# A change to a kernel

A Trainium2 kernel in Tile for eight cores. Each change is traced through the code before it is run; then its result is given, and at the end why.

## The inputs

From the reference program:

~~~python
kernel_name = 'mk_sandwich_d2_jaxref_r8_72d48a'
~~~

The reference program's inputs, by name, type and shape, before any split over the cores:

~~~text
L0_attn_x: bfloat16 [8, 512, 128]
L0_attn_ln1_w: bfloat16 [6, 128]
L0_attn_ln1_b: bfloat16 [6, 128]
L0_attn_wq: bfloat16 [6, 128, 128]
L0_attn_wk: bfloat16 [6, 128, 128]
L0_attn_wv: bfloat16 [6, 128, 128]
L0_attn_wo: bfloat16 [6, 128, 128]
L0_attn_bo: bfloat16 [6, 128]
L0_attn_ln2_w: bfloat16 [6, 128]
L0_attn_ln2_b: bfloat16 [6, 128]
L0_attn_w1: bfloat16 [6, 128, 512]
L0_attn_w2: bfloat16 [6, 512, 128]
L0_ffn_W_fc: bfloat16 [512, 128]
L0_ffn_W_proj: bfloat16 [128, 512]
L1_attn_Win: bfloat16 [128, 128]
L1_attn_bin_: bfloat16 [128]
L1_attn_A_log: bfloat16 [128, 64]
L1_attn_B: bfloat16 [128, 64]
L1_attn_C: bfloat16 [128, 64]
L1_attn_Dp: bfloat16 [128]
L1_attn_dt: bfloat16 [128]
L1_attn_Wout: bfloat16 [128, 128]
L1_attn_bout: bfloat16 [128]
L1_ffn_W_r: bfloat16 [128, 128]
L1_ffn_W_k: bfloat16 [128, 128]
L1_ffn_W_v: bfloat16 [128, 128]
L1_ffn_mu_r: bfloat16 [128]
L1_ffn_mu_k: bfloat16 [128]
~~~

## The kernel

This version passes the check below. Parts that the changes do not touch are left out, as marked.

~~~python
import math
import numpy as np
import ml_dtypes
import concourse.bass as bass
import concourse.tile as tile
from concourse import mybir
F = mybir.ActivationFunctionType
A = mybir.AluOpType
AX = mybir.AxisListType
BF = mybir.dt.bfloat16
# ... lines 11 to 16 stand in the diff
def input_shard_spec():
    return {
        "L0_attn_x": (SH, None, None),
        "L1_attn_A_log": (SH, None),
        "L1_attn_B": (SH, None),
        "L1_attn_C": (SH, None),
        "L1_attn_Dp": (SH,),
        "L1_attn_dt": (SH,),
    }
def _spike_thresholds():
    def count(y):
        m, c = 0.0, 0
        for _ in range(5):
# ... lines 30 to 33 left out
    for k in range(1, 6):
        lo, hi = 0.0, 4.0
        for _ in range(80):
            mid = 0.5 * (lo + hi)
            lo, hi = (lo, mid) if count(mid) >= k else (mid, hi)
        th.append(hi)
    return th
def _consts():
# ... lines 42 to 45 left out
    small = np.concatenate([eye, cen, blk, 0.5 * cen, np.kron(np.eye(8), np.ones((16, 1)))], axis=1).astype(bf)
# ... lines 47 to 51 left out
    fwd = np.stack([np.cos(ang), np.sin(ang)], axis=1).reshape(128, 2 * 4 * 512).astype(bf)
# ... lines 53 to 55 left out
    inv = (np.stack([np.cos(ang2), np.sin(ang2)], axis=1) / 512).reshape(128, 2 * 4 * 512).astype(bf)
    return small, fwd, inv
def kernel(tc, ins, outs):
# ... lines 59 to 64 left out
    H2 = range(2)
    with (
        tc.sbuf_pool(name="cst", bufs=1) as cst,
        tc.sbuf_pool(name="wrk", bufs=2) as wrk,
        tc.psum_pool(name="ps", bufs=1) as ps,
        nc.allow_low_precision(reason="bf16 branches"),
        nc.allow_non_contiguous_dma("weights"),
    ):
        V, S, G, T = nc.vector, nc.scalar, nc.gpsimd, nc.tensor
        def mm(out, lhsT, rhs, start=True, stop=True, **k):
            return T.matmul(out, lhsT, rhs, start=start, stop=stop, skip_group_check=True, **k)
        def bank(name, dt=F32, w=512):
            return ps.tile([128, w], dt, name=name, tag="w", bufs=5)
        def bgbank(name, dt=F32, w=512):
            return ps.tile([128, w], dt, name=name, tag="bg", bufs=1)
        def flat(ap):
            return ap.rearrange("p a b -> p (a b)")
# ... lines 82 to 84 left out
        x0 = cst.tile([128, 4, 128], BF, name="x0")
# ... lines 86 to 88 left out
        I, C, BLK, CH, HB = small[:, 0:128], small[:, 128:256], small[:, 256:384], small[:, 384:512], small[:, 512:520]
        rowsA = cst.tile([12, 128], BF, name="rowsA")
        rowsB = cst.tile([22, 128], BF, name="rowsB")
        wqkv = cst.tile([128, 6, 3, 128], BF, name="wqkv")
        wo2 = cst.tile([128, 6, 5, 128], BF, name="wo2")
        w1 = cst.tile([128, 6, 512], BF, name="w1")
# ... lines 95 to 113 left out
        binr = cst.tile([1, 128], BF, name="binr")
        D(binr[:], ins["L1_attn_bin_"][:].unsqueeze(0))
        dpr = cst.tile([1, 16], BF, name="dpr")
        D(dpr[:], ins["L1_attn_Dp"][:].unsqueeze(0))
        ssm = cst.tile([8, 3, 2, 64], BF, name="ssm")
# ... lines 119 to 122 left out
        fcw = cst.tile([128, 4, 128], BF, name="fcw")
        D(fcw[:], ins["L0_ffn_W_fc"].rearrange("(b f) c -> f b c", b=4))
        pjw = cst.tile([128, 512], BF, name="pjw")
        D(pjw[:], ins["L0_ffn_W_proj"][:, :])
        sq5 = cst.tile([128, 5, 128], BF, name="sq5")
        for k, n in enumerate(("L1_attn_Win", "L1_attn_Wout", "L1_ffn_W_r", "L1_ffn_W_k", "L1_ffn_W_v")):
            D(sq5[:, k], ins[n][:, :])
        fwd = cst.tile([128, 2, 4, 512], BF, name="fwd")
        D(fwd[:].rearrange("p a b c -> p (a b c)"), fwd_d[:, :])
# ... lines 132 to 137 left out
        eps = const("eps", 1e-5)
        eps25 = const("eps25", 25e-5)
        eps4 = const("eps4", 4e-5)
        oc = const("oc", 1.0 / 128, BF)
        o1 = const("o1", 1.0, BF, 128)
        nth = cst.tile([128, 5], F32, name="nth")
        for k in range(5):
            V.memset(nth[:, k:k + 1], -float(TH[k]))
        bs = cst.tile([128, 4, 6], F32, name="bs")
# ... lines 147 to 150 left out
        for h in H2:
            sl = slice(2 * h, 2 * h + 2)
            for t in (2 * h, 2 * h + 1):
                V.bn_stats(bs[:, t, :], x0[:, t, :])
            for t in (2 * h, 2 * h + 1):
                V.bn_aggr(mv[:, t, :], bs[:, t, :])
            S.activation(lv0[:, sl], mv[:, sl, 1], F.Ln, bias=eps[:, 0:1])
            S.activation(rs0[:, sl], lv0[:, sl], F.Exp, scale=-0.5)
        Ir = cst.tile([128, 128], F32R, name="Ir")
        V.tensor_copy(Ir[:], I)
        for t in range(4):
            V.tensor_scalar(h0[:, t, :], x0[:, t, :], mv[:, t, 0:1], rs0[:, t:t + 1], op0=A.subtract, op1=A.mult)
        Z = [ps.tile([128, 512], F32, name=f"Z{h}", tag="Z", bufs=2) for h in H2]
        def enter():
            for h in H2:
                for t in range(2):
                    mm(Z[h][:, t * 128:t * 128 + 128], h0[:, 2 * h + t, :], Ir[:], start=t == 0)
        enter()
        ZA = [z[:, 0:256] for z in Z]
        def columns(rows, n, name):
            p = bgbank(name + "_p", BF, 1024)
            T.transpose(p[:, 0:n], rows[:], I[0:n, 0:n])
            v = cst.tile([128, n], F32, name=name)
            V.tensor_copy(v[:], p[:, 0:n])
            b = cst.tile([128, n], BF, name=name + "b")
            V.tensor_copy(b[:], p[:, 0:n])
            return v, b
        vA, vAb = columns(rowsA, 12, "vA")
        last = [None]
# ... lines 180 to 243 stand in the diff
                while k >= 1:
                    dst = tr[:, :, at:at + k]
# ... lines 246 to 295 stand in the diff
                    kT = bank("kT")
                    mm(kT[:, 0:256], wf[:, 1, :], xs[h])
                    V.tensor_reduce(km[:, h:h + 1], kT[:, 0:256], axis=AX.X, op=A.max, negate=True)
                V.tensor_tensor(km[:, 2:3], km[:, 0:1], km[:, 1:2], op=A.min)
# ... lines 300 to 521 stand in the diff
                    hp = bank("hp2")
                    mm(hp[:, 0:256], fcT[:, b * 128:b * 128 + 128], z)
# ... lines 524 to 530 stand in the diff
            for h in H2:
                for b in range(4):
                    mm(yp[h][:, 0:256], pjT[:, b * 128:b * 128 + 128], h2s[h][b][:], start=b == 0, stop=b == 3)
            for k in range(5):
                for h in H2:
                    sk = wrk.tile([128, 256], BF, name="sk", tag=f"sk{h}", bufs=3)
                    if h == 0:
                        V.tensor_scalar(sk[:], yp[h][:, 0:256], float(TH[k]), None, op0=A.is_gt)
# ... lines 539 to 549 stand in the diff
                for t in range(2):
                    mm(up[:, t * 128:t * 128 + 128], z[:, t * 128:t * 128 + 128], winT, start=t == 0)
                V.tensor_tensor(u[:, 2 * h:2 * h + 2], up[:, 0:256].rearrange("p (a b) -> p a b", a=2), binb[:].unsqueeze(1).to_broadcast([128, 2, 128]), op=A.add)
            ufs = [bank("uf") for g in H2]
            for g in H2:
                for fb in range(2):
                    for cs in range(2):
                        at = (2 * fb + cs) * 128
                        for t in range(4):
                            f0 = (2 * g + fb) * 128
                            mm(ufs[g][:, at:at + 128], fwd[:, cs, t, f0:f0 + 128], u[:, t, :], start=t == 0 and fb == 0 and cs == 0)
            yts = [bank("yt") for h in H2]
            for g in H2:
                p = ufs[g]
                us = wrk.tile([128, 2, 2, 128], BF, name="us")
                S.activation(us[:].rearrange("p a b c -> p (a b c)"), p[:], F.Copy)
                pa = wrk.tile([128, 2, 2, 128], BF, name="pa")
                pb = wrk.tile([128, 2, 2, 128], BF, name="pb")
                V.tensor_tensor(pa[:], us[:], KRR[:, 2 * g:2 * g + 2], op=A.mult)
                V.tensor_tensor(pb[:], us[:], KII[:, 2 * g:2 * g + 2], op=A.mult)
                yr = wrk.tile([128, 2, 128], BF, name="yr")
                yi = wrk.tile([128, 2, 128], BF, name="yi")
                V.tensor_tensor(yr[:], pa[:, :, 0], pb[:, :, 1], op=A.subtract)
                V.tensor_tensor(yi[:], pa[:, :, 1], pb[:, :, 0], op=A.add)
                for cs, y in ((0, yr), (1, yi)):
# ... lines 575 to 591 stand in the diff
            (ra, rb), (ka, kb) = mixes
            bsb, rps, ovs, st = [None, None], [None, None], [None, None], [None, None]
            for h in (1, 0):
                fo = bgbank("fo")
                for t in range(2):
                    dst = fo[:, t * 128:t * 128 + 128]
                    mm(dst, I, x0[:, 2 * h + t, :], start=t == 0)
                    for tk in (t1, t2, t3):
                        mm(dst, tk[h][:, t * 128:t * 128 + 128], Ir[:], start=False)
                b_ = wrk.tile([128, 256], F32, name="bsb", tag=f"bsb{h}")
                S.activation(b_[:], fo[:, 0:256], F.Copy)
                bsb[h] = b_
            for h in (1, 0):
                rp, kp = bank("rp"), bank("kp")
# ... lines 606 to 618 left out
                S.activation(kr[:], kp[:, 0:256], F.Relu)
                V.tensor_tensor(k2[:], kr[:], kr[:], op=A.mult)
                rg = wrk.tile([128, 256], F32, name="rg", tag=f"rg{h}")
                last[0] = S.activation(rg[:], rp[:, 0:256], F.Tanh, scale=0.5)
                vv = bank("vv")
                for t in range(2):
                    mm(vv[:, t * 128:t * 128 + 128], k2[:, t * 128:t * 128 + 128], wvT, start=t == 0)
                ov = wrk.tile([128, 2, 128], F32, name="ov", tag=f"ov{h}")
                V.scalar_tensor_tensor(flat(ov[:]), rg[:], 1.0, vv[:, 0:256], op0=A.add, op1=A.mult)
                ovs[h] = ov
            table("natural_log_exp_and_others")
            for h in (1, 0):
# ... lines 631 to 638 left out
                S.activation(l_[:], m2[:, :, 1], F.Ln, bias=eps4[:, 0:1])
                r_ = wrk.tile([128, 2], F32, name="r4", tag=f"r4{h}")
                S.activation(r_[:], l_[:], F.Exp, scale=-0.5)
                t4 = wrk.tile([128, 2, 128], F32, name="t4", tag=f"t4{h}")
                for t in range(2):
                    V.tensor_scalar(t4[:, t, :], ov[:, t, :], m2[:, t, 0:1], r_[:, t:t + 1], op0=A.subtract, op1=A.mult)
                V.tensor_tensor(mine[h][:], flat(t4[:]), bsb[h][:], op=A.add)
# ... lines 646 to 654 left out
        with tc.collective(replica_groups=GROUP, shared_outs=[every[1][:], every[0][:]], sems=2) as cc:
            n_ = [cc.remote_dma_broadcast_einops(every[h][:], mine[h][:], remote_sem=cc.sems[h], repeat="R p f -> S p R f") for h in (1, 0)]
# ... lines 657 to 660 left out
~~~

## The check

Each version is built for the chip and then run in the instruction-level simulator with its race detector on. The run must end, and the outputs must be finite and agree with the reference within bounds. A version can fail by a data race, a semaphore race, a deadlock, NaN or inf, wrong values, a read of memory that it has not written, or a refusal by the build. The simulator fills memory that was never written with NaN and refuses most reads of bytes that still belong to an earlier tile. Tile gives a tile its slot at its first write; tiles of one tag take their slots in the order in which the code first writes them, while other ready work may be reordered; a deadlock over slots is found when the kernel is built.

## Change 1, to the kernel above

~~~diff
--- before.py
+++ after.py
@@ -11,6 +11,7 @@
 F32 = mybir.dt.float32
 F32R = mybir.dt.float32r
 DEPTH = 6
+FILLS = (4, 2, 2)
 NLIM, QLIM = 70.0, 12.0
 GROUP = [list(range(8))]
 SH = ("core_a", "core_b", "hbm")
@@ -180,64 +181,64 @@
         def table(name):
             ld = S.preload_act_table_set(name)
             tc.add_manual_dep(ld.ins, last[0].ins.name, mybir.DependencyInfo(mybir.DependencyClass.NoSync, mybir.DependencyReason.DATA))
-        def ln(h, src, cb=None, out=None, fine=False, e=eps):
-            cp = wrk.tile([128, 256], F32 if fine else BF, name="cp", tag=f"cp{h}{fine}")
-            sq = wrk.tile([128, 256], BF, name="sq", tag=f"sq{h}")
-            def copy():
+        def fill(n):
+            if n:
+                spare = bank("spare")
+                for _ in range(n):
+                    mm(spare[:, 0:128], I, C)
+        def lns(srcs, cb=None, outs_=(None, None), fine=False, e=eps, slot=lambda n: None, fills=(0, 0, 0)):
+            cp, sq, r, lv, rs, res = [], [], [], [], [], []
+            for h in H2:
+                sq.append(wrk.tile([128, 256], BF, name="sq", tag=f"sq{h}"))
+                S.activation(sq[h][:], srcs[h], F.Square, bias=0.0 if cb is None else cb)
+            for h in H2:
+                cp.append(wrk.tile([128, 256], F32 if fine else BF, name="cp", tag=f"cp{h}{fine}"))
                 if cb is None:
-                    V.tensor_copy(cp[:], src)
+                    V.tensor_copy(cp[h][:], srcs[h])
                 else:
-                    V.tensor_scalar(cp[:], src, cb, None, op0=A.add)
-            if True:
-                S.activation(sq[:], src, F.Square, bias=0.0 if cb is None else cb)
-                copy()
-            else:
-                copy()
-                V.tensor_tensor(sq[:], cp[:], cp[:], op=A.mult)
-            r = bank("lnr")
-            for t in range(2):
-                mm(r[:, 256 + t:257 + t], sq[:, t * 128:t * 128 + 128], oc[:])
-            spare = bank("spare")
-            for _ in range(6):
-                mm(spare[:, 0:128], I, sq[:, 0:128])
-            lv = wrk.tile([128, 2], F32, name="lv", tag=f"lv{h}")
-            S.activation(lv[:], r[:, 256:258], F.Ln, bias=e[:, 0:1])
-            rs = wrk.tile([128, 2], F32R if fine else BF, name="rs", tag=f"rs{h}{fine}")
-            last[0] = S.activation(rs[:], lv[:], F.Exp, scale=-0.5)
-            for t in range(2):
-                mm(r[:, t * 128:t * 128 + 128], rs[:, t:t + 1].to_broadcast([128, 128]), Ir[:] if fine else I)
-            if out is None:
-                out = wrk.tile([128, 256], F32R if fine else BF, name="xn", tag=f"xn{h}{fine}")[:]
-            a, b = cp[:], r[:, 0:256]
-            if len(out.shape) == 3:
-                a, b = (v.rearrange("p (a b) -> p a b", a=2) for v in (a, b))
-            V.tensor_tensor(out, a, b, op=A.mult)
-            return out
+                    V.tensor_scalar(cp[h][:], srcs[h], cb, None, op0=A.add)
+            slot("p")
+            slot("d")
+            for h in H2:
+                fill(fills[h])
+                r.append(bank("lnr"))
+                for t in range(2):
+                    mm(r[h][:, 256 + t:257 + t], sq[h][:, t * 128:t * 128 + 128], oc[:])
+            fill(fills[2])
+            for h in H2:
+                lv.append(wrk.tile([128, 2], F32, name="lv", tag=f"lv{h}"))
+                S.activation(lv[h][:], r[h][:, 256:258], F.Ln, bias=e[:, 0:1])
+                rs.append(wrk.tile([128, 2], F32R if fine else BF, name="rs", tag=f"rs{h}{fine}"))
+                last[0] = S.activation(rs[h][:], lv[h][:], F.Exp, scale=-0.5)
+            slot("a")
+            for h in H2:
+                for t in range(2):
+                    mm(r[h][:, t * 128:t * 128 + 128], rs[h][:, t:t + 1].to_broadcast([128, 128]), Ir[:] if fine else I)
+                o = outs_[h]
+                if o is None:
+                    o = wrk.tile([128, 256], F32R if fine else BF, name="xn", tag=f"xn{h}{fine}")[:]
+                a, b = cp[h][:], r[h][:, 0:256]
+                if len(o.shape) == 3:
+                    a, b = (v.rearrange("p (a b) -> p a b", a=2) for v in (a, b))
+                V.tensor_tensor(o, a, b, op=A.mult)
+                res.append(o)
+            return res
         If = cst.tile([128, 128], F32, name="If")
         G.tensor_copy(If[:], I)
-        bqs = cst.tile([128, 6, 4], F32, name="bqs")
-        def prep_a(i):
-            wf = cst.tile([128, 3, 128], BF, name=f"wf{i}")
+        bqs = cst.tile([128, 6, 2], F32, name="bqs")
+        P = [{} for _ in range(DEPTH)]
+        def prep_pool(i):
+            d = P[i]
             E = V if i == 0 else G
-            E.tensor_scalar(flat(wf[:]), flat(wqkv[:, i]), vA[:, i:i + 1], 1.0, op0=A.mult, op1=A.mult)
-            pb = bgbank("pq")
-            mm(pb[:, 0:1], wqkv[:, i, 0, :], vAb[:, 6 + i:7 + i])
-            mm(pb[:, 1:2], wqkv[:, i, 2, :], vAb[:, 6 + i:7 + i])
-            sqw = wrk.tile([128, 256], BF, name="sqw")
-            G.tensor_tensor(sqw[:], flat(wf[:])[:, 0:256], flat(wf[:])[:, 0:256], op=A.mult)
-            bq = bqs[:, i, :]
-            V.tensor_copy(bq[:, 0:2], pb[:, 0:2])
-            return dict(wf=wf, bq=bq, sqw=sqw)
-        def prep_b(i, d, cb):
-            E = V if i == 0 else G
-            l2w, l2b, bo = vBs[0][:, i:i + 1], vBs[1][:, 6 + i:7 + i], vBs[1][:, 12 + i:13 + i]
+            l2w = vBs[0][:, i:i + 1]
+            if i:
+                prep_wf(i)
             woc = cst.tile([128, 5, 128], BF, name=f"woc{i}")
             smm = wrk.tile([128, 5], F32, name="smm")
             if i == 0:
                 sm = wrk.tile([128, 5], F32, name="sm")
                 V.tensor_reduce(sm[:], wo2[:, i], axis=AX.X, op=A.add)
                 V.tensor_scalar(smm[:], sm[:], 1.0 / 128, None, op0=A.mult)
-                V.tensor_tensor(woc[:], wo2[:, i], smm[:].unsqueeze(2).to_broadcast([128, 5, 128]), op=A.subtract)
             else:
                 tr = wrk.tile([128, 5, 128], F32, name="tr")
                 src, k, at = wo2[:, i], 64, 0
@@ -246,50 +247,72 @@
                     G.tensor_tensor(dst, src[:, :, 0:k], src[:, :, k:2 * k], op=A.add)
                     src, at, k = dst, at + k, k // 2
                 G.tensor_scalar(smm[:].unsqueeze(2), src, 1.0 / 128, 1.0, op0=A.mult, op1=A.mult)
-                G.tensor_tensor(woc[:], wo2[:, i], smm[:].unsqueeze(2).to_broadcast([128, 5, 128]), op=A.subtract)
+            E.tensor_tensor(woc[:], wo2[:, i], smm[:].unsqueeze(2).to_broadcast([128, 5, 128]), op=A.subtract)
             w1f = cst.tile([128, 512], BF, name=f"w1f{i}")
             E.tensor_scalar(w1f[:], w1[:, i], l2w, 0.99, op0=A.mult, op1=A.mult)
-            pb = bgbank("pb")
-            for k in range(2):
-                mm(pb[:, 10 + k:11 + k], d["sqw"][:, k * 128:k * 128 + 128], o1[:, 0:1])
-            V.tensor_copy(d["bq"][:, 2:4], pb[:, 10:12])
+            d.update(woc=woc, w1f=w1f)
+        def prep_wf(i):
+            wf = cst.tile([128, 3, 128], BF, name=f"wf{i}")
+            (V if i == 0 else G).tensor_scalar(flat(wf[:]), flat(wqkv[:, i]), vA[:, i:i + 1], 1.0, op0=A.mult, op1=A.mult)
+            P[i]["wf"] = wf
+        def u1(i):
+            pb = P[i]["pb"] = bank("pq")
+            for k, w in enumerate((0, 2)):
+                mm(pb[:, k:k + 1], wqkv[:, i, w, :], vAb[:, 6 + i:7 + i], start=k == 0)
             for b in range(4):
-                mm(pb[:, b:b + 1], w1[:, i, b * 128:b * 128 + 128], l2b)
+                mm(pb[:, 2 + b:3 + b], w1[:, i, b * 128:b * 128 + 128], vBs[1][:, 6 + i:7 + i], start=False)
+        def u2(i):
+            pb = P[i].pop("pb")
+            V.tensor_copy(bqs[:, i], pb[:, 0:2])
             b1 = cst.tile([128, 4], F32, name=f"b1{i}")
-            V.tensor_scalar(b1[:], pb[:, 0:4], 0.99, None, op0=A.mult)
-            bb = wrk.tile([128, 5], BF, name="bb")
-            V.tensor_copy(bb[:, 0:4], pb[:, 0:4])
-            V.tensor_copy(bb[:, 4:5], d["bq"][:, 1:2])
-            mm(pb[:, 8:9], woc[:, 0, :], bb[:, 4:5], stop=False)
-            mm(pb[:, 8:9], C, bo, start=False)
+            V.tensor_scalar(b1[:], pb[:, 2:6], 0.99, None, op0=A.mult)
+            bb = cst.tile([128, 5], BF, name=f"bb{i}")
+            V.tensor_copy(bb[:], pb[:, 1:6])
+            P[i].update(bq=bqs[:, i], b1=b1, bb=bb)
+        def u3(i):
+            pl, bb, woc = P["bg"], P[i]["bb"], P[i]["woc"]
+            mm(pl[:, 256:257], woc[:, 0, :], bb[:, 0:1], start=False)
+            mm(pl[:, 256:257], C, vBs[1][:, 12 + i:13 + i], start=False)
             for b in range(4):
-                mm(pb[:, 9:10], woc[:, 1 + b, :], bb[:, b:b + 1], start=b == 0, stop=b == 3)
+                mm(pl[:, 257:258], woc[:, 1 + b, :], bb[:, 1 + b:2 + b], start=False)
+        def u4(i):
+            pl = P["bg"]
             cbs = cst.tile([128, 2], F32, name=f"cbs{i}")
-            if cb is None:
-                V.tensor_copy(cbs[:, 0:1], pb[:, 8:9])
+            if i == 0:
+                V.tensor_copy(cbs[:, 0:1], pl[:, 256:257])
             else:
-                V.tensor_tensor(cbs[:, 0:1], pb[:, 8:9], cb, op=A.add)
-            V.scalar_tensor_tensor(cbs[:, 1:2], pb[:, 9:10], 0.01, cbs[:, 0:1], op0=A.mult, op1=A.add)
-            pt = bgbank("pt", BF, 1024)
+                V.tensor_tensor(cbs[:, 0:1], pl[:, 256:257], P[i - 1]["cf"], op=A.add)
+            V.scalar_tensor_tensor(cbs[:, 1:2], pl[:, 257:258], 0.01, cbs[:, 0:1], op0=A.mult, op1=A.add)
+            P[i].update(ca=cbs[:, 0:1], cf=cbs[:, 1:2])
+        def u5(i):
+            pt = P[i]["pt"] = bgbank("pt", BF, 1024)
             for b in range(4):
                 T.transpose(pt[:, b * 128:b * 128 + 128], w1[:, i, b * 128:b * 128 + 128], I)
-            w1t = wrk.tile([128, 512], BF, name="w1t")
-            S.activation(w1t[:], pt[:, 0:512], F.Copy)
-            pl = bgbank("pl")
+        def u6(i):
+            w1t = P[i]["w1t"] = cst.tile([128, 512], BF, name=f"w1t{i}")
+            S.activation(w1t[:], P[i].pop("pt")[:, 0:512], F.Copy)
+        def u7(i):
             for b in range(4):
-                mm(pl[:, 0:128], w1t[:, b * 128:b * 128 + 128], woc[:, 1 + b, :], start=b == 0, stop=b == 3)
-            lin = cst.tile([128, 128], BF, name=f"lin{i}")
-            V.tensor_scalar(lin[:], pl[:, 0:128], l2w, 0.01, op0=A.mult, op1=A.mult)
-            d.update(w1f=w1f, woc=woc, b1=b1, lin=lin, ca=cbs[:, 0:1], cf=cbs[:, 1:2])
-        P = [prep_a(0)]
+                mm(P["bg"][:, 0:128], P[i]["w1t"][:, b * 128:b * 128 + 128], P[i]["woc"][:, 1 + b, :], start=b == 0)
+        def u8(i):
+            lin = P[i]["lin"] = cst.tile([128, 128], BF, name=f"lin{i}")
+            V.tensor_scalar(lin[:], P["bg"][:, 0:128], vBs[0][:, i:i + 1], 0.01, op0=A.mult, op1=A.mult)
+        P = dict(enumerate(P))
+        prep_wf(0)
         vs = [cst.tile([128, 2, 128], BF, name=f"vs{h}") for h in H2]
         vBs = []
-        def layer(i, safe=False, between=None):
+        plan = {}
+        def layer(i, safe=False, fills=FILLS):
+            def at(where):
+                def go(eng=""):
+                    if not safe:
+                        for f in plan.pop((i, where + eng), ()):
+                            f()
+                return go
             d = P[i]
             wf = d["wf"]
             cb = P[i - 1]["cf"] if i else None
-            kq, vp, ek, eq = [], [], [], []
-            xs = [ln(h, ZA[h], cb) for h in H2]
+            xs = lns(ZA, cb, slot=at("ln1"), fills=fills)
             if safe:
                 km = wrk.tile([128, 3], F32, name="km")
                 for h in H2:
@@ -300,222 +323,309 @@
                 dk = wrk.tile([128, 128], BF, name="dk")
                 V.tensor_scalar(dk[:], I, km[:, 2:3], None, op0=A.mult)
                 dq = wrk.tile([128, 128], BF, name="dq")
-                V.tensor_scalar(dq[:], I, d["bq"][:, 0:1], None, op0=A.mult)
-            for h in H2:
-                x = xs[h]
-                q, v = bank("kq"), bank("vp")
-                kq.append(q), vp.append(v)
-                e1 = wrk.tile([128, 256], BF, name="eq", tag=f"eq{h}")
-                e2 = wrk.tile([128, 256], BF, name="ek", tag=f"ek{h}")
-                eq.append(e1), ek.append(e2)
-                def qside():
-                    mm(q[:, 256:512], wf[:, 0, :], x, start=h == 0)
+                V.tensor_scalar(dq[:], I, bqs[:, i, 0:1], None, op0=A.mult)
+            kq, vp, ek, eq = [], [], [], []
+            for h in H2:
+                kq.append(bank("kq"))
+                vp.append(bank("vp"))
+                eq.append(wrk.tile([128, 256], BF, name="eq", tag=f"eq{h}"))
+                ek.append(wrk.tile([128, 256], BF, name="ek", tag=f"ek{h}"))
+                q, x = kq[h], xs[h]
+                mm(q[:, 256:512], wf[:, 0, :], x)
+                for t in range(2):
+                    mm(q[:, t * 128:t * 128 + 128], x[:, t * 128:t * 128 + 128], wf[:, 1, :], start=False)
                     if safe:
-                        qt = bank("qt")
-                        for t in range(2):
-                            mm(qt[:, t * 128:t * 128 + 128], x[:, t * 128:t * 128 + 128], wf[:, 0, :], start=t == 0)
-                            mm(qt[:, t * 128:t * 128 + 128], o1[:], dq[:], start=False)
-                        nm = wrk.tile([128, 16], F32, name="nm")
-                        V.tensor_reduce(nm[:], qt[:, 0:256].rearrange("p (a b) -> p a b", b=16), axis=AX.X, op=A.max, negate=True)
-                        nme = wrk.tile([128, 16, 16], BF, name="nme")
-                        V.tensor_copy(nme[:], nm[:].unsqueeze(2).to_broadcast([128, 16, 16]))
-                        for t in range(2):
-                            mm(q[:, 256 + t * 128:384 + t * 128], flat(nme[:, 8 * t:8 * t + 8, :]), I, start=False)
-                    return lambda: S.activation(e1[:], q[:, 256:512], F.Exp, bias=d["bq"][:, 0:1])
-                def kside():
+                        mm(q[:, t * 128:t * 128 + 128], o1[:], dk[:], start=False)
+                if safe:
+                    qt = bank("qt")
                     for t in range(2):
-                        mm(q[:, t * 128:t * 128 + 128], x[:, t * 128:t * 128 + 128], wf[:, 1, :], start=h == 1 and t == 0)
-                        if safe:
-                            mm(q[:, t * 128:t * 128 + 128], o1[:], dk[:], start=False)
-                    return lambda: S.activation(e2[:], q[:, 0:256], F.Exp)
-                order = (qside, kside) if h == 0 else (kside, qside)
-                acts = [f() for f in order]
-                for a in acts:
-                    a()
-                for t in range(2):
-                    mm(v[:, t * 128:t * 128 + 128], x[:, t * 128:t * 128 + 128], wf[:, 2, :], start=t == 0)
-                V.tensor_copy(flat(vs[h][:]), v[:, 0:256])
-            if between is not None:
-                between()
+                        mm(qt[:, t * 128:t * 128 + 128], x[:, t * 128:t * 128 + 128], wf[:, 0, :], start=t == 0)
+                        mm(qt[:, t * 128:t * 128 + 128], o1[:], dq[:], start=False)
+                    nm = wrk.tile([128, 16], F32, name="nm")
+                    V.tensor_reduce(nm[:], qt[:, 0:256].rearrange("p (a b) -> p a b", b=16), axis=AX.X, op=A.max, negate=True)
+                    nme = wrk.tile([128, 16, 16], BF, name="nme")
+                    V.tensor_copy(nme[:], nm[:].unsqueeze(2).to_broadcast([128, 16, 16]))
+                    for t in range(2):
+                        mm(q[:, 256 + t * 128:384 + t * 128], flat(nme[:, 8 * t:8 * t + 8, :]), I, start=False)
+                for t in range(2):
+                    mm(vp[h][:, t * 128:t * 128 + 128], x[:, t * 128:t * 128 + 128], wf[:, 2, :], start=t == 0)
+            at("mid")("d")
+            for h in H2:
+                S.activation(eq[h][:], kq[h][:, 256:512], F.Exp, bias=bqs[:, i, 0:1])
+                S.activation(ek[h][:], kq[h][:, 0:256], F.Exp)
+                V.tensor_copy(flat(vs[h][:]), vp[h][:, 0:256])
+            def sums(h):
+                for t in range(2):
+                    mm(vp[h][:, 256 + 8 * t:264 + 8 * t], eq[h][:, t * 128:t * 128 + 128], HB, start=t == 0)
+            def spread(h):
+                for t in range(2):
+                    mm(vp[h][:, t * 128:t * 128 + 128], flat(x_[h][:, 8 * t:8 * t + 8, :]), I, start=False)
             cx = bank("cx")
-            for h in H2:
+            def context(h):
                 for t in range(2):
                     mm(cx[:, 0:128], vs[h][:, t, :], ek[h][:, t * 128:t * 128 + 128], start=h == 0 and t == 0)
-            for h in H2:
                 for t in range(2):
                     mm(cx[:, 128:129], ek[h][:, t * 128:t * 128 + 128], o1[:, 0:1], start=False)
+            sums(0)
+            at("mid")("p")
+            context(0)
+            sums(1)
+            context(1)
+            x_ = []
+            for h in H2:
+                r_ = wrk.tile([128, 16], F32, name="rq", tag=f"rq{h}")
+                V.reciprocal(r_[:], vp[h][:, 256:272])
+                x_.append(wrk.tile([128, 16, 16], BF, name="rse", tag=f"rse{h}"))
+                V.tensor_copy(x_[h][:], r_[:].unsqueeze(2).to_broadcast([128, 16, 16]))
             cm = wrk.tile([128, 128], BF, name="cm")
             V.tensor_tensor(cm[:], cx[:, 0:128], BLK, op=A.mult)
             rk = wrk.tile([128, 1], F32, name="rk")
             V.reciprocal(rk[:], cx[:, 128:129])
+            spread(0)
+            spread(1)
             mm(cx[:, 256:384], cm[:], d["woc"][:, 0, :], start=False)
             M = wrk.tile([128, 128], BF, name="M")
-            V.tensor_scalar(M[:], cx[:, 256:384], rk[:, 0:1], 1.0, op0=A.mult, op1=A.mult)
-            for h in H2:
-                for t in range(2):
-                    mm(vp[h][:, 256 + 8 * t:264 + 8 * t], eq[h][:, t * 128:t * 128 + 128], HB, start=t == 0)
-                r_ = wrk.tile([128, 16], F32, name="rq", tag=f"rq{h}")
-                V.reciprocal(r_[:], vp[h][:, 256:272])
-                x_ = wrk.tile([128, 16, 16], BF, name="rse", tag=f"rse{h}")
-                V.tensor_copy(x_[:], r_[:].unsqueeze(2).to_broadcast([128, 16, 16]))
-                for t in range(2):
-                    mm(vp[h][:, t * 128:t * 128 + 128], flat(x_[:, 8 * t:8 * t + 8, :]), I, start=False)
+            S.activation(M[:], cx[:, 256:384], F.Copy, scale=rk[:, 0:1])
+            for h in H2:
                 n_ = wrk.tile([128, 256], BF, name="qn", tag=f"qn{h}")
                 V.tensor_tensor(n_[:], eq[h][:], vp[h][:, 0:256], op=A.mult)
                 mm(ZA[h], M[:], n_[:], start=False)
-            xs = [ln(h, ZA[h], d["ca"]) for h in H2]
-            for h in H2:
-                x = xs[h]
-                hss = []
-                for b in range(4):
-                    hp = bank("hp")
-                    mm(hp[:, 0:256], d["w1f"][:, b * 128:b * 128 + 128], x)
-                    hs = wrk.tile([128, 256], BF, name="hs", tag=f"hs{h}", bufs=4)
-                    if b == 1 or (b == 3 and h == 0):
-                        V.tensor_scalar(hs[:], hp[:, 0:256], d["b1"][:, b:b + 1], 0.0, op0=A.add, op1=A.max)
-                    else:
-                        S.activation(hs[:], hp[:, 0:256], F.Relu, bias=d["b1"][:, b:b + 1])
-                    hss.append(hs)
-                mm(ZA[h], d["lin"][:], x, start=False)
-                for b in range(4):
-                    mm(ZA[h], d["woc"][:, 1 + b, :], hss[b][:], start=False)
-        def first():
-            vBs.extend(columns(rowsB, 22, "vB"))
-            prep_b(0, P[0], None)
-        def late():
-            def transposed(src, n, name, dt=BF):
-                p = bgbank(name + "_p", BF, 1024)
+            xs = lns(ZA, d["ca"], slot=at("ln2"), fills=fills)
+            hss = [[], []]
+            def hidden(h, b):
+                hp = bank("hp")
+                mm(hp[:, 0:256], d["w1f"][:, b * 128:b * 128 + 128], xs[h])
+                hs = wrk.tile([128, 256], BF, name="hs", tag=f"hs{h}", bufs=4)
+                if b % 2:
+                    V.tensor_scalar(hs[:], hp[:, 0:256], d["b1"][:, b:b + 1], 0.0, op0=A.add, op1=A.max)
+                else:
+                    S.activation(hs[:], hp[:, 0:256], F.Relu, bias=d["b1"][:, b:b + 1])
+                hss[h].append(hs)
+            def back(h, bs):
+                for b in bs:
+                    mm(ZA[h], d["woc"][:, 1 + b, :], hss[h][b][:], start=False)
+            for b in range(4):
+                hidden(0, b)
+            hidden(1, 0)
+            hidden(1, 1)
+            hidden(1, 2)
+            mm(ZA[0], d["lin"][:], xs[0], start=False)
+            hidden(1, 3)
+            back(0, range(4))
+            mm(ZA[1], d["lin"][:], xs[1], start=False)
+            back(1, range(4))
+            at("end")("p")
+        R = {}
+        def flip(src, n, name, dt=BF):
+            def pe():
+                p = R[name + "p"] = bank(name + "_p", BF, 1024)
                 for k in range(n):
                     T.transpose(p[:, k * 128:k * 128 + 128], src(k), I)
-                o = cst.tile([128, n * 128], dt, name=name)
-                S.activation(o[:], p[:, 0:n * 128], F.Copy)
-                return o
-            fcT = transposed(lambda k: fcw[:, k, :], 4, "fcT", F32R)
-            pjT = transposed(lambda k: pjw[:, k * 128:k * 128 + 128], 4, "pjT", F32R)
-            s4 = transposed(lambda k: sq5[:, (0, 2, 3, 4)[k], :], 4, "s4")
-            winT, wrT, wkT, wvT = (s4[:, k * 128:k * 128 + 128] for k in range(4))
-            po = bgbank("po")
-            mm(po[:, 0:128], sq5[:, 1, :], C)
-            mm(po[:, 128:129], C, vBs[1][:, 18:19], start=False)
-            mm(po[:, 256:384], o1[0:1, :], binr[:], start=False)
-            woutT = cst.tile([128, 128], BF, name="woutT")
-            V.tensor_copy(woutT[:], po[:, 0:128])
-            boutc = cst.tile([128, 1], F32, name="boutc")
-            V.tensor_copy(boutc[:], po[:, 128:129])
-            binb = cst.tile([128, 128], BF, name="binb")
-            V.tensor_copy(binb[:], po[:, 256:384])
-            mixes = []
-            for k, wt in ((19, wrT), (20, wkT)):
+            def act():
+                o = R[name] = cst.tile([128, n * 128], dt, name=name)
+                S.activation(o[:], R.pop(name + "p")[:, 0:n * 128], F.Copy)
+            return pe, act
+        def out_pe():
+            p = R["po"] = bank("po")
+            mm(p[:, 0:128], sq5[:, 1, :], C)
+            mm(p[:, 128:129], C, vBs[1][:, 18:19], start=False)
+            mm(p[:, 256:384], o1[0:1, :], binr[:], start=False)
+        def out_act():
+            p = R.pop("po")
+            for name, sl, w, dt in (("woutT", slice(0, 128), 128, BF), ("boutc", slice(128, 129), 1, F32), ("binb", slice(256, 384), 128, BF)):
+                R[name] = cst.tile([128, w], dt, name=name)
+                S.activation(R[name][:], p[:, sl], F.Copy)
+        def mix_pool():
+            R["mixes"] = []
+            for k, at in ((19, 1), (20, 2)):
+                wt = R["s4"][:, at * 128:at * 128 + 128]
                 a = cst.tile([128, 128], BF, name=f"mixa{k}")
-                V.tensor_scalar(a[:], wt, vBs[0][:, k:k + 1], None, op0=A.mult)
+                G.tensor_scalar(a[:], wt, vBs[0][:, k:k + 1], 1.0, op0=A.mult, op1=A.mult)
                 om = cst.tile([128, 1], F32, name=f"om{k}")
-                V.tensor_scalar(om[:], vBs[0][:, k:k + 1], -1.0, 1.0, op0=A.mult, op1=A.add)
+                G.tensor_scalar(om[:], vBs[0][:, k:k + 1], -1.0, 1.0, op0=A.mult, op1=A.add)
                 b = cst.tile([128, 128], BF, name=f"mixb{k}")
-                V.tensor_scalar(b[:], wt, om[:, 0:1], None, op0=A.mult)
-                mixes.append((a, b))
-            return fcT, pjT, winT, wvT, woutT, boutc, binb, mixes
-        def kgen():
-            a1 = cst.tile([8, 2, 64], F32, name="a1")
+                G.tensor_scalar(b[:], wt, om[:, 0:1], 1.0, op0=A.mult, op1=A.mult)
+                R["mixes"].append((a, b))
+        def k1_act():
+            a1 = R["a1"] = cst.tile([8, 2, 64], F32, name="a1")
             S.activation(a1[:], ssm[:, 0], F.Exp, scale=-1.0)
             dtb = dtt[:].unsqueeze(2).to_broadcast([8, 2, 64])
-            ld = cst.tile([8, 2, 2, 64], F32, name="ld")
-            V.tensor_tensor(ld[:, 0], a1[:], dtb, op=A.mult)
+            ld = R["ld"] = cst.tile([8, 2, 2, 64], F32, name="ld")
             cb = cst.tile([8, 2, 64], F32, name="cb")
-            V.tensor_tensor(cb[:], ssm[:, 1], ssm[:, 2], op=A.mult)
-            V.tensor_tensor(ld[:, 1], cb[:], dtb, op=A.mult)
-            lt_p = bgbank("lt_p")
+            G.tensor_tensor(cb[:], ssm[:, 1], ssm[:, 2], op=A.mult)
+            G.tensor_tensor(ld[:, 1], cb[:], dtb, op=A.mult)
+            G.tensor_tensor(ld[:, 0], a1[:], dtb, op=A.mult)
+            io = R["io"] = cst.tile([128, 128], F32, name="io")
+            G.iota(io[:], [[4, 128]], base=0, channel_multiplier=0, allow_small_or_imprecise_dtypes=True)
+            R["wq4"] = cst.tile([128, 8, 2, 4], F32R, name="wq4")
+            G.tensor_scalar(R["wq4"][:].rearrange("p a b c -> p (a b c)"), io[:, 0:64], 0.0, 1.0, op0=A.mult, op1=A.mult)
+            R["pwe"] = cst.tile([128, 8, 128], F32R, name="pwe")
+        def k2_pe():
+            p = R["ltp"] = bank("lt_p")
             for k in range(2):
-                T.transpose(lt_p[:, 8 * k:8 * k + 8], ld[:, k].rearrange("d h n -> d (h n)"), If[0:8, 0:8])
-            lt = cst.tile([128, 16], F32, name="lt")
-            V.tensor_copy(lt[:], lt_p[:, 0:16])
-            io = cst.tile([128, 128], F32, name="io")
-            G.iota(io[:], [[4, 128]], base=0, channel_multiplier=0, allow_small_or_imprecise_dtypes=True)
-            pw = cst.tile([128, 8, 128], F32, name="pw")
-            G.tensor_tensor(pw[:], lt[:, 0:8].unsqueeze(2).to_broadcast([128, 8, 128]), io[:].unsqueeze(1).to_broadcast([128, 8, 128]), op=A.mult)
-            pwe = cst.tile([128, 8, 128], F32R, name="pwe")
-            for k in range(4):
-                S.activation(pwe[:, 2 * k:2 * k + 2], pw[:, 2 * k:2 * k + 2], F.Exp, scale=-1.0)
-            wq4 = cst.tile([128, 8, 2, 4], F32R, name="wq4")
-            V.tensor_scalar(wq4[:].rearrange("p a b c -> p (a b c)"), io[:, 0:64], 0.0, None, op0=A.mult)
+                T.transpose(p[:, 8 * k:8 * k + 8], R["ld"][:, k].rearrange("d h n -> d (h n)"), If[0:8, 0:8])
+            mm(p[:, 16:32], o1[0:1, :], dpr[:], start=False)
+        def k3_dve():
+            lt = R["lt"] = cst.tile([128, 32], F32, name="lt")
+            V.tensor_copy(lt[:], R.pop("ltp")[:, 0:32])
+        def k4_act(ks):
+            def go():
+                if "lneg" not in R:
+                    R["lneg"] = cst.tile([128, 8], F32, name="lneg")
+                    G.tensor_scalar(R["lneg"][:], R["lt"][:, 0:8], -1.0, 1.0, op0=A.mult, op1=A.mult)
+                for k in ks:
+                    S.activation(R["pwe"][:, k], R["io"][:], F.Exp, scale=R["lneg"][:, k:k + 1])
+            return go
+        def k5_act():
             eq4 = cst.tile([128, 4, 8], F32, name="eq4")
             for q in range(4):
-                S.activation(eq4[:, q, :], lt[:, 0:8], F.Exp, scale=-float(q))
+                S.activation(eq4[:, q, :], R["lt"][:, 0:8], F.Exp, scale=-float(q))
             for hh in range(2):
                 sl = slice(64 * hh, 64 * hh + 64)
                 for q in range(4):
-                    V.tensor_tensor(wq4[sl, :, hh, q], eq4[sl, q, :], lt[sl, 8:16], op=A.mult)
-            kk_p = bgbank("kk_p")
+                    G.tensor_tensor(R["wq4"][sl, :, hh, q], eq4[sl, q, :], R["lt"][sl, 8:16], op=A.mult)
+        def k6_pe():
+            p = R["kkp"] = bank("kk_p")
             for dd in range(8):
-                mm(kk_p[:, dd * 8:dd * 8 + 8], pwe[:, dd, :], wq4[:, dd].rearrange("p a b -> p (a b)"))
-            kk = cst.tile([128, 4, 16], BF, name="kk")
-            V.tensor_copy(kk[:].rearrange("p q (h d) -> p d h q", h=2), kk_p[:, 0:64].rearrange("p (d h q) -> p d h q", h=2, q=4))
-            kf_p = bgbank("kf_p")
-            for cs in range(2):
+                mm(p[:, dd * 8:dd * 8 + 8], R["pwe"][:, dd, :], R["wq4"][:, dd].rearrange("p a b -> p (a b)"))
+        def k7_dve():
+            kk = R["kk"] = cst.tile([128, 4, 16], BF, name="kk")
+            V.tensor_copy(kk[:].rearrange("p q (h d) -> p d h q", h=2), R.pop("kkp")[:, 0:64].rearrange("p (d h q) -> p d h q", h=2, q=4))
+        kmine = cst.tile([128, 128], BF, name="kmine")
+        def k8_pe(cs):
+            def go():
+                p = R["kfp"] = bank("kf_p")
                 for fb in range(4):
-                    sl = slice((cs * 4 + fb) * 16, (cs * 4 + fb) * 16 + 16)
                     for q in range(4):
-                        mm(kf_p[:, sl], fwd[:, cs, q, fb * 128:fb * 128 + 128], kk[:, q, :], start=q == 0, stop=q == 3 and cs == 1)
-                    if cs == 0:
-                        mm(kf_p[:, sl], o1[0:1, :], dpr[:], start=False)
-            kmine = cst.tile([128, 128], BF, name="kmine")
-            V.tensor_copy(kmine[:], kf_p[:, 0:128])
-            kall = cst.tile([128, 8, 128], BF, name="kall")
+                        mm(p[:, fb * 16:fb * 16 + 16], fwd[:, cs, q, fb * 128:fb * 128 + 128], R["kk"][:, q, :], start=q == 0)
+            return go
+        def k9_dve(cs):
+            def go():
+                p = R.pop("kfp")
+                if cs:
+                    V.tensor_copy(kmine[:, 64:128], p[:, 0:64])
+                else:
+                    dp = R["lt"][:, 16:32].unsqueeze(1).to_broadcast([128, 4, 16])
+                    V.tensor_tensor(kmine[:, 0:64].rearrange("p (a b) -> p a b", a=4), p[:, 0:64].rearrange("p (a b) -> p a b", a=4), dp, op=A.add)
+            return go
+        kall = cst.tile([128, 8, 128], BF, name="kall")
+        def kshare():
             with tc.collective(replica_groups=GROUP, shared_outs=[kall[:]], sems=1) as cc:
                 (rk_,) = cc.sems
                 n_ = cc.remote_dma_broadcast_einops(kall[:], kmine[:], remote_sem=rk_, repeat="R p f -> S p R f")
                 cc.wait_inc(rk_, n_, acquire=[kall[:]])
-            kv = kall[:].rearrange("p r (s d) -> p s r d", s=8)
-            KRR = cst.tile([128, 4, 2, 128], BF, name="KRR")
-            KII = cst.tile([128, 4, 2, 128], BF, name="KII")
-            for cs in H2:
-                G.tensor_copy(KRR[:, :, cs, :].rearrange("p s (r d) -> p s r d", r=8), kv[:, 0:4])
-                G.tensor_copy(KII[:, :, cs, :].rearrange("p s (r d) -> p s r d", r=8), kv[:, 4:8])
-            xt_p = bgbank("xt_p", BF, 1024)
-            for t in range(4):
-                T.transpose(xt_p[:, t * 128:t * 128 + 128], x0[:, t, :], I)
-            x0T = cst.tile([128, 512], BF, name="x0T")
-            V.tensor_copy(x0T[:], xt_p[:, 0:512])
-            return KRR, KII, x0T
-        def guard():
-            g4 = cst.tile([128, 4], F32, name="g4")
-            gb = cst.tile([128, 6], F32, name="gb")
+        g4 = cst.tile([128, 4], F32, name="g4")
+        gi = cst.tile([1, 1], mybir.dt.int32, name="gi")
+        def g1_pool():
+            R["sqw"] = cst.tile([128, 6, 256], BF, name="sqw")
+            for i in range(DEPTH):
+                w = flat(P[i]["wf"][:])[:, 0:256]
+                G.tensor_tensor(R["sqw"][:, i], w, w, op=A.mult)
+            gb = R["gb"] = cst.tile([128, 6], F32, name="gb")
             G.tensor_tensor(gb[:], bqs[:, :, 0], bqs[:, :, 0], op=A.mult)
-            V.tensor_reduce(g4[:, 0:1], gb[:], axis=AX.X, op=A.max)
-            V.tensor_reduce(g4[:, 1:2], bqs[:, :, 2:4], axis=AX.XY, op=A.max)
-            V.tensor_scalar(g4[:, 2:3], g4[:, 0:1], 1.0 / QLIM**2, None, op0=A.mult)
-            V.scalar_tensor_tensor(g4[:, 3:4], g4[:, 1:2], 128.0 / NLIM**2, g4[:, 2:3], op0=A.mult, op1=A.max)
-            gp = bgbank("gp")
-            T.transpose(gp[0:1, 0:128], g4[:, 3:4], If[:])
-            g1 = cst.tile([1, 2], F32, name="g1")
-            V.tensor_reduce(g1[:, 0:1], gp[0:1, 0:128], axis=AX.X, op=A.max)
-            gi = cst.tile([1, 1], mybir.dt.int32, name="gi")
-            V.tensor_scalar(gi[:], g1[:, 0:1], 1.0, None, op0=A.is_gt)
-            return gi
-        for i in range(DEPTH):
-            layer(i, between=first if i == 0 else None)
-            if i + 1 < DEPTH:
-                P.append(prep_a(i + 1))
-                prep_b(i + 1, P[i + 1], P[i]["cf"])
-            if i == 1:
-                KRR, KII, x0T = kgen()
-            if i == 3:
-                fcT, pjT, winT, wvT, woutT, boutc, binb, mixes = late()
-            if i == 4:
-                gi = guard()
+            G.tensor_scalar(gb[:], gb[:], 1.0 / QLIM**2, 1.0, op0=A.mult, op1=A.mult)
+        def g2_pe():
+            p = R["gp"] = bank("gp")
+            for i in range(DEPTH):
+                for k in range(2):
+                    mm(p[:, 2 * i + k:2 * i + k + 1], R["sqw"][:, i, k * 128:k * 128 + 128], o1[:, 0:1], start=i == 0 and k == 0)
+        def g3_dve():
+            V.tensor_reduce(g4[:, 0:1], R["gb"][:], axis=AX.X, op=A.max)
+            V.tensor_reduce(g4[:, 1:2], R.pop("gp")[:, 0:12], axis=AX.X, op=A.max)
+            V.scalar_tensor_tensor(g4[:, 3:4], g4[:, 1:2], 128.0 / NLIM**2, g4[:, 0:1], op0=A.mult, op1=A.max)
+        def g4_pe():
+            T.transpose(P["bg"][0:1, 256:384], g4[:, 3:4], If[:])
+        def g5_dve():
+            g1 = cst.tile([1, 1], F32, name="g1")
+            V.tensor_reduce(g1[:], P["bg"][0:1, 256:384], axis=AX.X, op=A.max)
+            V.tensor_scalar(gi[:], g1[:], 1.0, None, op0=A.is_gt)
+        def bg():
+            P["bg"] = bgbank("pl")
+        def go(i, where, *fs):
+            plan.setdefault((i, where), []).extend(fs)
+        U = lambda f, i: (lambda: f(i))
+        for j in range(1, DEPTH):
+            go(j - 1, "ln1p", U(u1, j))
+            go(j - 1, "midd", U(u2, j))
+            go(j - 1, "endp", U(u5, j))
+            go(j, "ln1a", U(u6, j))
+        for j in range(DEPTH):
+            go(j, "midp", bg)
+            if j:
+                go(j, "midp", U(u7, j))
+            if j + 1 < DEPTH:
+                go(j, "midp", U(u3, j + 1))
+                go(j, "ln2d", U(u4, j + 1))
+            if j:
+                go(j, "ln2d", U(u8, j))
+        fl = [flip(lambda t: x0[:, t, :], 4, "x0T"), flip(lambda k: fcw[:, k, :], 4, "fcT", F32R),
+              flip(lambda k: pjw[:, k * 128:k * 128 + 128], 4, "pjT", F32R), flip(lambda k: sq5[:, (0, 2, 3, 4)[k], :], 4, "s4")]
+        for j, (pe, act) in enumerate(fl):
+            go(j + 1, "ln2p", pe)
+            go(j + 1, "ln2a", act)
+        go(4, "ln2a", mix_pool)
+        go(5, "ln2p", out_pe)
+        go(5, "ln2a", out_act)
+        go(0, "ln2a", k1_act)
+        go(1, "ln1p", k2_pe)
+        go(1, "midd", k3_dve)
+        go(2, "ln1a", k4_act((0, 1)))
+        go(2, "ln2a", k5_act)
+        go(3, "ln1a", k4_act((2, 3)))
+        go(4, "ln1a", k4_act((4, 5)))
+        go(3, "ln2a", k4_act((6, 7)))
+        go(4, "ln2p", k6_pe)
+        go(4, "ln2d", k7_dve)
+        go(5, "ln1p", k8_pe(0))
+        go(5, "midd", k9_dve(0))
+        go(4, "midd", g1_pool)
+        go(5, "ln1p", g2_pe)
+        go(5, "midd", g3_dve)
+        go(5, "midp", g4_pe)
+        go(5, "ln2d", g5_dve)
+        go(5, "ln2p", k8_pe(1))
+        go(5, "ln2d", k9_dve(1), kshare)
+        vBs.extend(columns(rowsB, 22, "vB"))
+        prep_pool(0)
+        u1(0)
+        u2(0)
+        u5(0)
+        u6(0)
+        bg()
+        u7(0)
+        u3(0)
+        u4(0)
+        u8(0)
+        for j in range(1, DEPTH):
+            prep_pool(j)
+        layer(0)
+        ENG = mybir.EngineType
+        with tc.manual_schedule(engines={ENG.PE, ENG.Activation, ENG.DVE}):
+            for i in range(1, DEPTH):
+                layer(i)
+        assert not plan, plan
         kept = {(k, h): cst.tile([128, 256], F32R, name=f"t{k}_{h}") for k in (1, 2, 3) for h in H2}
         mine = [cst.tile([128, 256], BF, name=f"mine{h}") for h in H2]
         def keep(k, h):
             return kept[k, h][:]
+        KRR = cst.tile([128, 4, 2, 128], BF, name="KRR")
+        KII = cst.tile([128, 4, 2, 128], BF, name="KII")
         def rest():
+            x0T, fcT, pjT, woutT, boutc, binb = (R[n] for n in ("x0T", "fcT", "pjT", "woutT", "boutc", "binb"))
+            winT, wvT, mixes = R["s4"][:, 0:128], R["s4"][:, 384:512], R["mixes"]
+            kv = kall[:].rearrange("p r (s d) -> p s r d", s=8)
+            for cs in H2:
+                G.tensor_copy(KRR[:, :, cs, :].rearrange("p s (r d) -> p s r d", r=8), kv[:, 0:4])
+                G.tensor_copy(KII[:, :, cs, :].rearrange("p s (r d) -> p s r d", r=8), kv[:, 4:8])
             t1, t2, t3, XA = [], [], [], []
-            for h in H2:
-                t1.append(ln(h, ZA[h], P[5]["cf"], keep(1, h), fine=True))
+            t1 = lns(ZA, P[5]["cf"], [keep(1, h) for h in H2], fine=True)
+            for h in H2:
                 x = Z[h][:, 256:512]
                 mm(x, C, x0T[:, h * 256:h * 256 + 256], stop=False)
                 mm(x, Ir[:], t1[h], start=False)
                 XA.append(x)
             h2s = [[], []]
-            zs = [ln(h, XA[h], fine=True) for h in H2]
+            zs = lns(XA, fine=True)
             for h in H2:
                 z = zs[h]
                 for b in range(4):
@@ -524,7 +634,7 @@
                     h2 = wrk.tile([128, 256], F32R, name="h2", tag=f"h2{h}", bufs=4)
                     hr = wrk.tile([128, 256], F32, name="hr", tag=f"hr{h}")
                     S.activation(hr[:], hp[:, 0:256], F.Relu)
-                    (G if b == 1 else V).tensor_tensor(h2[:], hr[:], hr[:], op=A.mult)
+                    V.tensor_tensor(h2[:], hr[:], hr[:], op=A.mult)
                     h2s[h].append(h2)
             yp = [bank("yp") for h in H2]
             cn = [bank("cnt") for h in H2]
@@ -539,11 +649,11 @@
                     else:
                         S.activation(sk[:], yp[h][:, 0:256], F.Sign, bias=nth[:, k:k + 1])
                     mm(cn[h][:, 0:256], (C, CH)[h], sk[:], start=k == 0, stop=k == 4)
-            for h in H2:
-                t2.append(ln(h, cn[h][:, 0:256], None, keep(2, h), e=eps25))
+            t2 = lns([c[:, 0:256] for c in cn], None, [keep(2, h) for h in H2], e=eps25)
+            for h in H2:
                 mm(XA[h], Ir[:], t2[h], start=False)
             u = wrk.tile([128, 4, 128], BF, name="u")
-            zs = [ln(h, XA[h]) for h in H2]
+            zs = lns(XA)
             for h in H2:
                 z = zs[h]
                 up = bank("up")
@@ -575,17 +685,19 @@
                     for h in H2:
                         for fb in range(2):
                             mm(yts[h][:, 0:256], y[:, fb, :], inv[:, cs, 2 * g + fb, h * 256:h * 256 + 256], start=g == 0 and cs == 0 and fb == 0)
+            ops = []
             for h in H2:
                 ys = wrk.tile([128, 256], BF, name="ys", tag=f"ys{h}")
                 S.activation(ys[:], yts[h][:, 0:256], F.Copy)
                 op_ = bank("op")
                 mm(op_[:, 0:256], woutT[:], ys[:])
-                t3.append(ln(h, op_[:, 0:256], boutc[:, 0:1], keep(3, h)))
+                ops.append(op_[:, 0:256])
+            t3 = lns(ops, boutc[:, 0:1], [keep(3, h) for h in H2])
+            for h in H2:
                 mm(XA[h], Ir[:], t3[h], start=False)
             z3 = wrk.tile([128, 4, 130], BF, name="z3")
             V.memset(z3[:, 3, 0:2], 0.0)
-            for h in H2:
-                ln(h, XA[h], None, z3[:, 2 * h:2 * h + 2, 2:130])
+            lns(XA, None, [z3[:, 2 * h:2 * h + 2, 2:130] for h in H2])
             table("exp_and_others")
             cur = lambda s: z3[:, s, 2:130]
             prv = lambda s: z3[:, s - 1, 2:130] if s else z3[:, 3, 1:129]
~~~

### Trace

1. Hunks in order.
- `FILLS = (4, 2, 2)`: dummy matmul counts.
- `ln` becomes `lns`: both halves together, tags `cp`, `sq`, `lv`, `rs`, `xn`, PSUM tag `w` (`lnr`, `spare`), with slots for planned work.
- `prep_a`/`prep_b` split into `prep_pool`, `prep_wf` and `u1` to `u8`. `pq` moves to tag `w`; `pt` and `pl` stay on tag `bg`; `bqs` shrinks to [128, 6, 2].
- `layer`: attention reordered, `vp` reused for sums and spreads, `M` made on ScalarE.
- `late`, `kgen`, `guard` cut into pieces under `plan`, most results in `R`.
- Setup, `layer(0)`, then layers 1 to 5 under `manual_schedule`.
- `rest`: calls follow `lns`; one square moves from `G` to `V`.

2. Do the names exist before use? `P = [{} ...]` is followed by `P = dict(enumerate(P))`, so `P["bg"]` is legal. `vBs.extend(...)` precedes `prep_pool(0)`. `prep_wf(0)` gives `P[0]["wf"]`; `prep_pool(i)` calls `prep_wf(i)` for the rest. `d["woc"]` and `d["w1f"]` are set for all six before `layer(0)`. `b1` of j comes from `u2(j)` at (j-1, `midd`); `ca` and `cf` from `u4(j)` at (j-1, `ln2d`); `lin` from `u8(j)` at (j, `ln2d`), before `d["lin"]` is read. These chains are complete.

3. `R` pieces: `k1_act` at (0, ln2a), `k2_pe` (1, ln1p), `k3_dve` (1, midd), `lneg` made at (2, ln1a), `k5_act` (2, ln2a). The `pwe` columns are done at layers 2, 3, 3 and 4 (ln1a), before `k6_pe` at (4, ln2p). `kk` follows at (4, ln2d) and `k8_pe(0)` at (5, ln1p). `mix_pool` is appended after the `s4` activation under (4, ln2a), so `R["s4"]` exists. Every producer comes first.

4. Can tag `w` with five slots lock? Layer 1: `u1(2)` takes one (`pq`), `k2_pe` one (`lt_p`); `spare`, `lnr0`, `lnr1` fill the rest, a spare being free once its matmuls end. Then `kq0`, `vp0`, `kq1` take over the `lnr` and spare slots; the last reader of each `lnr` is the `tensor_tensor(o, a, b, ...)` on VectorE. `vp1` has a slot once `pq` or `lt_p` is freed. Their readers, `u2(2)` and `k3_dve`, stand later in code but on VectorE, behind the two normalising multiplies only, and need nothing from `vp1`. TensorE waits for VectorE, which is not waiting for it. `cx` gets the last slot: kq0, vp0, kq1, vp1, cx is five. Layer 5 has the same pattern with `kf_p` and `gp`. No cycle shows, given per-engine order.

5. Layer 5 at ln2: `out_pe` and `k8_pe(1)` hold two; `lnr0`, `lnr1` and a spare make five. `kf_p` is read at `ln2d`, `po` at `ln2a`; neither needs a later bank. Closed.

6. Do the flags inside `vp` still work? `sums(h)` starts with `start=t == 0` on columns 256:264. The Trainium skill's PSUM page says that a first matmul clears the bits of the whole bank in its quadrants, not the data. So V's values stay readable for the `vs` copy, and `spread` with `start=False` finds clear bits on 0:256 and overwrites. `kq` is alike: `q[:, 256:512]` starts, the K halves overwrite. `cx` starts at h 0, t 0. Column 128 then accumulates over four matmuls, the first finding a clear bit. These hold.

7. The same question for `pl`. `u3` has only `start=False`: `mm(pl[:, 256:257], woc[:, 0, :], bb[:, 0:1], start=False)` and the rest. It relies on an earlier start in that tile, from `u7`: `start=b == 0`. Setup: `bg()`, `u7(0)`, `u3(0)`. `u7(0)` clears the bank; `u3(0)` overwrites 256 and 257 and sets their bits. Good.

8. Layers j = 1 to 4: the list for (j, `midp`) is `bg`, `u7(j)`, `u3(j+1)`, so the start comes first. Layer 5: `bg`, `u7(5)`, `g4_pe`; also started.

9. Layer 0: `go(j, "midp", bg)`, then `if j: go(j, "midp", U(u7, j))` is skipped, then `U(u3, 1)` is added. The list is `bg`, `u3(1)`. `bg()` makes a new `pl` tile, and its first write is a matmul with `start=False`. No matmul into this tile has a start.

10. Which bits does it meet? Tag `bg` has `bufs=1`, so it is the same bank as setup's `pl`. Between `u3(0)` and `u3(1)` no other `bg` tile is written: `u5(1)` is at (0, `endp`), later. `u4(0)` and `u8(0)` only read. So the bits of columns 256 and 257 are set by `u3(0)`, and the bytes are the old tile's sums for layer 0.

11. Hence `u3(1)` adds to the earlier tile's bytes where it must overwrite. Accumulation reads those bytes, which the new tile never wrote; the simulator refuses most reads of bytes still belonging to an earlier tile. If it merely added, `u4(1)` would put layer 0's bias sums into `cbs` of layer 1, and `P[i - 1]["cf"]` would carry them into all later layers. Could slot release clear the bits? Only TensorE instructions change them on this chip, so no.

12. Other places. `g4_pe` overwrites row 0 at 256:384 of `pl`, which is not accumulated after. `M` by `S.activation(..., scale=rk[:, 0:1])` is a [128, 1] operand in SBUF, legal. GpSimd pieces read only SBUF, `lt`, `eq4`, `s4`, `vBs` among them. `g1_pool` reads `bqs[:, :, 0]`, filled for all six by layer 4's `midd`, as `u2(5)` is appended under (4, `midd`) before `g1_pool`.

13. Weighing: schedules, slots and names close. The one fault is in layer 0's `pl` tile, certain on every schedule, because `u3(1)` has no starting matmul before it. It is expected to be met as a read of another tile's data in the accumulation; wrong values are the second possibility, and a pass would need that read to go unchecked and the stale bias sums to be harmless.

Verdict before the run: it reads memory that it has not written, or goes out of bounds (chance of passing: 14 in 100).

### Result

The version read memory that it had not written, or went out of bounds.

~~~text
concourse.bass_interp.WorkerFailure: Worker process crashed during simulation: 1 (exit code 1), 2 (exit code 1), 3 (exit code 1), 4 (exit code 1), 5 (exit code 1), 6 (exit code 1), 7 (exit code 1), 8 (exit code 1)
Worker 1 raised RuntimeError: Attempt to read data for psum tensor pl_433 (id: 19) accessed memory that's potentially conflicting with
- pl_257 (line 80, id: 7)
(The other workers' errors are in this exception's `raised`, and on stderr.)
~~~

## Trying a fix

Steps 9 to 11 found it: `pl_433` is layer 0's tile, first written by `u3(1)`, and `pl_257` is the setup's tile in the same bank. A repair must start that group inside `u3` only when `u7` has not, which is `i == 1`.

~~~diff
--- before.py
+++ after.py
@@ -272,5 +272,5 @@
         def u3(i):
             pl, bb, woc = P["bg"], P[i]["bb"], P[i]["woc"]
-            mm(pl[:, 256:257], woc[:, 0, :], bb[:, 0:1], start=False)
+            mm(pl[:, 256:257], woc[:, 0, :], bb[:, 0:1], start=i == 1)
             mm(pl[:, 256:257], C, vBs[1][:, 12 + i:13 + i], start=False)
             for b in range(4):
~~~

The start clears the bank's bits, so column 256 is overwritten, then accumulated, and column 257 is overwritten by its first matmul. For every other `i` the preceding `u7` still supplies the start, and its sums in columns 0:128 are untouched. No tile, slot or instruction is added. The risk left is a fault in layers 1 to 5 or `rest` that this early stop hid, such as a race around `kshare`. Chance of passing: 77 in 100.

The patched version passed the check.

The pass confirms that a start before the sums that `u3(1)` makes in layer 0's tile is enough, and that no second fault stopped the check; it was not run on a chip. The patch cures the fault and gives up nothing of the change. The cause's "must start that group inside `u3` only when `u7` has not" is too strict: `u7`'s sums are complete by then and a start clears only bits, so `start=True` for each `i` would also do. No other printed place needs mending.

## Why change 1 failed

The rule, from the Trainium skill's PSUM page: a matmul without the first flag accumulates where the bit is set, and a matmul with it clears the bits of its whole bank in the quadrants it writes. Before the change `prep_b` opened both sums itself: `mm(pb[:, 8:9], woc[:, 0, :], bb[:, 4:5], stop=False)` took the default start, and column 9 had `start=b == 0`. By the same page a chip would silently add layer 0's bias sums to layer 1's, so it would be harmed (not run).

The trace in hindsight. Steps 9 to 11 decided it. One false count is in step 4: "`spare`, `lnr0`, `lnr1` fill the rest" names one spare, while `fill` runs three times per `lns` of a layer with 4, 2 and 2, each taking its own `bank("spare")`. Step 5's "`lnr0`, `lnr1` and a spare make five" makes the same count. The order written is spare, lnr0, spare, lnr1, spare; spares free once their matmuls end, so the conclusion of no cycle is kept. The patched version has the same slot plan and names, and the same flags elsewhere, so its pass settles the doubts of steps 2 to 6 and 12 for the check.

To carry over. When matmul pieces are split into planned slots and share one PSUM tile, list for each trip, the first above all, which matmul opens the tile with a start; a piece skipped by an `if j:` may have been the opener.
